# A change to a kernel

A Trainium2 kernel in raw Bass. Each change is traced through the code before it is run; then its result is given, and at the end why.

## The inputs

From the reference program:

~~~python
kernel_name = 'mk_lm_tower_d1_tok_ids2048_r4_d1a29d'
~~~

The reference program's inputs, by name, type and shape:

~~~text
x: int32 [8, 512]
L0_tok_emb_table: float32 [50257, 128]
L0_tok_conv_w: float32 [128, 128, 3]
L0_tok_conv_b: float32 [128]
L0_tok_spos0: float32 [128, 128]
L0_tok_spos1: float32 [128, 128]
L0_attn_w_qkv: float32 [1536, 512]
L0_attn_w_proj: float32 [512, 512]
L0_ffn_gate_w: float32 [512, 8]
L0_ffn_w1: float32 [8, 512, 256]
L0_ffn_b1: float32 [8, 256]
L0_ffn_w2: float32 [8, 256, 512]
L0_ffn_b2: float32 [8, 512]
L0_ffn_shared_w1: float32 [512, 512]
L0_ffn_shared_b1: float32 [512]
L0_ffn_shared_w2: float32 [512, 512]
L0_ffn_shared_b2: float32 [512]
~~~

## The kernel

This version passes the check below. Parts that the changes do not touch are left out, as marked.

~~~python
from contextlib import ExitStack
import numpy as np
import concourse.bass as bass
from concourse import mybir
P = 128
ALU = mybir.AluOpType
ACT = mybir.ActivationFunctionType
AX = mybir.AxisListType.X
F32 = mybir.dt.float32
F16 = mybir.dt.float16
BF16 = mybir.dt.bfloat16
I32 = mybir.dt.int32
B, T = 8, 512
CH = 128
N = 4 * CH
C = T
H, DH = 16, 32
NT, KT = N // P, C // P
G, HG = 4, 4
E_, HID = 8, 256
SH = 512
# ... lines 22 to 32 left out
def build(nc, ids, emb, pe_tab, conv_w, conv_b, spos0, spos1, wqkv, wproj, gate_w, w1, b1, w2, b2,
          sw1, sb1, sw2, sb2, ident_in, mask_in, maskT_in, tri_in, lanes_in, out):
    h1_dram = nc.dram_tensor("h1_rows", [B * N, C], F32, kind="Internal").ap()
    x2_dram = nc.dram_tensor("x2_rows", [B * N, 2 * C], F16, kind="Internal").ap()
# ... lines 37 to 40 left out
def attention_phase(nc, ids, emb, pe_tab, conv_w, conv_b, spos0, spos1, wqkv, wproj,
                    ident_in, mask_in, maskT_in, h1_dram, x2_dram, qk_dram):
    ctx = ExitStack()
    with ctx:
        def sb(name, shape, dt):
            return ctx.enter_context(nc.sbuf_tensor(name, shape, dt))
        def ps(name, shape, dt):
            return ctx.enter_context(nc.psum_tensor(name, shape, dt))
        def sem(name):
            return ctx.enter_context(nc.semaphore(name))
# ... lines 51 to 121 left out
        loaded = sem("loaded")
# ... lines 123 to 129 left out
        def signal(name, per, giver):
            given[giver].append(sem(name))
            return given[giver][-1], per
# ... lines 133 to 192 left out
        def until(eng, signal, b, k):
            s, per = signal
            eng.wait_ge(s, b * per + k + 1)
            if eng in (nc.gpsimd, nc.sync) and not isinstance(b, int):
                eng.sem_inc(passed, 1)
# ... lines 198 to 323 left out
        def _(pool):
# ... lines 325 to 333 left out
            for t in range(B * NT):
                nc.gpsimd.indirect_dma_start(
                    out=emb_all[:, t, :], out_offset=None, in_=emb,
                    in_offset=bass.IndirectOffsetOnAxis(ap=idx[:, t:t + 1], axis=0)).then_inc(gathered, 16)
# ... lines 338 to 340 left out
            def to_integers(rows, asked, given_, b, rs):
                for r in rs:
                    until(pool, asked, b, r + 1)
                    nc.gpsimd.tensor_scalar(rows.xqi[:, r, :], rows.hc[:, r, :], ROUND, None,
                                            ALU.subtract).then_inc(given_[0], 1)
            def parts_of(b, n):
                g, w = n // 2, n % 2
                until(pool, part_step, b, n + 1)
                nc.gpsimd.tensor_tensor(parts[:, g // 2, w, 1, g % 2, :], qk32[:, w, :], parts[:, g // 2, w, 0, g % 2, :],
                                        ALU.subtract).then_inc(parts_ready[0], 1)
# ... lines 351 to 356 left out
            def group_at(b, g, back):
# ... lines 358 to 363 left out
                nc.gpsimd.tensor_tensor(mr2[:, :, :], mr[:, :, :], m, ALU.subtract).then_inc(max_step[0], 1)
# ... lines 365 to 377 left out
            def halves(b, r):
# ... lines 379 to 385 left out
                nc.gpsimd.tensor_tensor(x2p[:, r % 2, 1, :], x2[:, r, :], x2p[:, r % 2, 0, :],
                                        ALU.subtract).then_inc(x2p_ready[0], 1)
# ... lines 388 to 396 left out
        def _(act):
            start_at_one(act, "act")
            act.wait_ge(consts_set, 5)
            act.wait_ge(loaded, 16 * 11)
# ... lines 401 to 408 left out
            def tokens_at(b, hs):
# ... lines 410 to 416 left out
                if hs == 18:
                    full(b, T_CONV)
                    nc.scalar.activation(h[:, 2, PAD:], ps_f[:, :], ACT.Identity,
                                         bias=convb[:, 0:1]).then_inc(h_ready[0], 1)
# ... lines 421 to 425 left out
                if hs in (27, 28):
                    if hs == 27:
                        until(act, fvar_ready, b, 1)
                    for r in range(2 * hs - 54, 2 * hs - 52):
                        nc.scalar.activation(fr.hc[:, r, :], h[:, r, PAD:], ACT.Identity,
                                             bias=fr.negmean[:, r:r + 1]).then_inc(fc_ready[0], 1)
            def q_at(b, hs):
                if hs in (1, 2):
                    if hs == 1:
                        until(act, ff_ready, b, 1)
                    for r in range(2 * hs - 2, 2 * hs):
                        nc.scalar.activation(fr.hc[:, r, :], fr.hc[:, r, :], ACT.Copy, bias=ROUND,
                                             scale=fr.fscale[:, r:r + 1]).then_inc(fq_ready[0], 1)
# ... lines 439 to 450 left out
            def v_at(b, hs, tokens):
                if hs in range(1, 1 + NT):
# ... lines 453 to 458 left out
                    nc.scalar.activation(V[:, i, :], ps_f[:, :], ACT.Copy,
                                         scale=vstep[:, i:i + 1]).then_inc(v_ready[0], 1)
            def maxima_at(b, g, i, q):
                pass
            def group_at(b, g, back):
# ... lines 464 to 466 left out
                nc.scalar.copy(mT[:, :], ps_b[:, :].bitcast(F16)[:, 0:N]).then_inc(mT_ready[0], 1)
            def scores_at(b, k, q, tail=False):
# ... lines 469 to 474 left out
                nc.scalar.activation(pT[:, k % 2, 2 * q:2 * q + 2, 0:w], ps_s2[:, :, 0:w], ACT.Exp,
                                     scale=escale[:, 0:1]).then_inc(p_ready[0], 1)
            def back_at(b, hs, alone):
# ... lines 478 to 481 left out
                if hs in (8, 9):
                    if hs == 8:
                        until(act, bf_ready, b, 1)
                    for r in range(2 * hs - 16, 2 * hs - 14):
                        nc.scalar.activation(bk.hc[:, r, :], bk.hc[:, r, :], ACT.Copy, bias=ROUND,
                                             scale=bk.fscale[:, r:r + 1]).then_inc(bq_ready[0], 1)
# ... lines 488 to 492 left out
        def _(dve):
            start_at_one(dve, "dve")
            nw = [0]
            def wlink(ins):
                nw[0] += 1
                ins.then_inc(w_step, 1)
                dve.wait_ge(w_step, nw[0])
            dve.wait_ge(loaded, 16 * 11)
# ... lines 501 to 504 left out
            for t in range(2):
                nc.vector.tensor_reduce(wsum[:, t:t + 1], wstage[:, :, cols[t]], axis=mybir.AxisListType.XY,
                                        op=ALU.add, apply_absolute_value=True).then_inc(w_summed, 1)
# ... lines 508 to 518 left out
            dve.wait_ge(gathered, 16 * B * NT)
# ... lines 520 to 522 left out
            def less_maximum(b, use, src):
                nc.vector.tensor_reduce(cmax[:, :], src, axis=AX, op=ALU.max).then_inc(tok_step[0], 1)
                until(dve, tok_step, b, 3 * use + 1)
                nc.vector.tensor_tensor(xs[:, :, :], src, cmax[:, :].unsqueeze(2).to_broadcast([P, NT, CH]),
                                        ALU.subtract).then_inc(xs_ready[0], 1)
            def normalised(b, use):
                until(dve, ex_ready, b, use + 1)
                nc.vector.tensor_reduce(csum[:, :], xs[:, :, :], axis=AX, op=ALU.add).then_inc(tok_step[0], 1)
                until(dve, tok_step, b, 3 * use + 2)
                nc.vector.reciprocal(crec[:, :], csum[:, :]).then_inc(tok_step[0], 1)
# ... lines 533 to 538 left out
            def largest(b, rows, asked, rs):
                for r in rs:
                    until(dve, asked, b, r + 1)
                    last = nc.vector.tensor_reduce(rows.amax[:, r:r + 1], rows.hc[:, r, :], axis=AX, op=ALU.max,
                                                   apply_absolute_value=True)
                return last
            def statistic(b, rows, src, r, asked, n, step):
                until(dve, asked, b, n)
                nc.vector.bn_stats(rows.stats[:, r, :], src).then_inc(step[0], 1)
            def aggregate(b, rows, step, n, given_):
# ... lines 549 to 552 left out
                last.then_inc(step[0], 1)
                until(dve, step, b, n + 1)
                nc.vector.tensor_scalar(rows.negmean[:, :], rows.mv[:, :, 0], -1.0, None, ALU.mult)
                nc.vector.tensor_scalar(rows.vare[:, :], rows.mv[:, :, 1], EPS, None, ALU.add).then_inc(given_[0], 1)
            def tokens_at(b, hs):
                if hs == 15:
                    nc.vector.scalar_tensor_tensor(x_tm[:, :, :], emb_all[:, bass.ds(b * NT, NT), :],
                                                   float(np.sqrt(np.float32(CH))), pe_tm[:, :, :],
                                                   ALU.mult, ALU.add).then_inc(x_ready[0], 1)
# ... lines 562 to 581 left out
                if hs == 30:
# ... lines 583 to 588 left out
                    nc.vector.reciprocal(fr.arec[:, :], fr.aval[:, :]).then_inc(fr_step[0], 1)
# ... lines 590 to 624 left out
            def scores_at(b, s, q, tail=False):
                if s % NT == 0 and q == 1 and not (at_start(b) and s == 0):
                    seq, g = (b, s // NT) if s else (b - 1, G)
                    until(dve, pv_done, seq, NT * g)
                    nc.vector.reciprocal(rden[:, :], ps_den[:, :]).then_inc(norm_step[0], 1)
                    until(dve, norm_step, seq, g)
                    nc.vector.tensor_tensor(oT[:, g - 1, :], ps_o[:, :], rden[:, :], ALU.mult).then_inc(o_normed[0], 1)
            def back_at(b, hs, alone):
# ... lines 633 to 636 left out
                if hs == 7:
# ... lines 638 to 641 left out
                    nc.vector.reciprocal(bk.arec[:, :], bk.aval[:, :]).then_inc(bk_step[0], 1)
# ... lines 643 to 646 left out
                if hs in range(14, 14 + NT):
# ... lines 648 to 651 left out
                    nc.vector.scalar_tensor_tensor(h1[:, i, :], ps_b[:, :], bk.astep[:, i:i + 1], h1[:, i, :],
                                                   ALU.mult, ALU.add).then_inc(h1_ready[0], 1)
# ... lines 654 to 658 left out
                if hs in (20, 21):
# ... lines 660 to 663 left out
                    for r in range(2 * hs - 40, 2 * hs - 38):
                        nc.vector.tensor_scalar(x2[:, r, :], h1[:, r, :], bk.mv[:, r, 0:1], bk.rstd[:, r:r + 1],
                                                ALU.subtract, ALU.mult).then_inc(x2_ready[0], 1)
            sequences(dve, maxima_at, scores_at, v_at, q_at, tokens_at, back_at, group_at)
        @block.tensor
        def _(pe):
# ... lines 670 to 811 left out
            def back_at(b, hs, alone):
# ... lines 813 to 830 left out
                else:
                    i = u - B_PROJ
                    for k in range(KT):
                        last = nc.tensor.matmul(ps_b[:, :], bk.xqT[:, k, i * P:(i + 1) * P], wq[:, k, 3 * C:],
                                                start=(k == 0), stop=(k == KT - 1))
                last.then_inc(back_full[0], 1)
            sequences(pe, maxima_at, scores_at, v_at, q_at, tokens_at, back_at, group_at)
def ffn_phase(nc, ident_in, tri_in, lanes_in, gate_w, w1, b1, w2, b2, sw1, sb1, sw2, sb2, h1_dram, x2_dram, out):
    TT = B * N // P
    TILES = 2 * TT + E_
# ... lines 841 to 847 stand in the diff
    y_dram = nc.dram_tensor("expert_rows", [TILES * P, C], F32, kind="Internal").ap()
    ctx = ExitStack()
    with ctx:
        def sb(name, shape, dt):
            return ctx.enter_context(nc.sbuf_tensor(name, shape, dt))
        def sem(name):
            return ctx.enter_context(nc.semaphore(name))
# ... lines 855 to 861 left out
        ew = sb("f_ew", [P, E_, WROW], I32)
        sw1p = sb("f_sw1p", [P, KT, 2, SH], F16)
        sw2p = sb("f_sw2p", [P, FS, 2, C], F16)
        gwp = sb("f_gwp", [P, KT, 2, E_], F16)
        gws = sb("f_gws", [P, KT, E_], F32)
        sb1c = sb("f_sb1c", [P, FS], F32)
        sb2r = sb("f_sb2r", [P, C], F32)
        b2r = sb("f_b2r", [P, E_, C], F32)
        base = sb("f_base", [P, NT, C], F32)
# ... lines 871 to 886 stand in the diff
        act_h = sb("f_act", [P, 2, N], F32)
        gp = sb("f_gp", [P, FS, 2, N], F16)
        L = sb("f_L", [P, TT, E_], F32)
        eqs = sb("f_eqs", [P, TT, E_], F32)
# ... lines 891 to 918 left out
        wcur = big[:, 0:2 * WROW].bitcast(I32).rearrange("p (z w) -> p z w", z=2)
        ga = act_h[:, :, :].rearrange("p a n -> p (a n)").rearrange("p (z f n) -> p z f n", z=D, f=FE)
        gq = gp[:, 0:2, :, :].rearrange("p f a n -> p (f a n)").rearrange("p (z f a n) -> p z f a n", z=D, f=FE, a=2)
        yt = big[:, 4608:4608 + D * C].rearrange("p (z c) -> p z c", z=D)
        yg = ew[:, 0:5, :].rearrange("p e w -> p (e w)").bitcast(F32)[:, 0:D * 2 * C].rearrange(
            "p (z k c) -> p z k c", z=D, k=2)
        bt = h1t
        PS = ctx.enter_context(nc.psum_tensor("f_ps", [P, 8, 512], F32))
        loaded = sem("f_loaded")
        gated = sem("f_gated")
        set_up = sem("f_set_up")
        cast = sem("f_cast")
        passed = sem("f_passed")
        max_ready = sem("f_max_ready")
        all_max = sem("f_all_max")
# ... lines 934 to 939 stand in the diff
        route_dve = sem("f_route_dve")
        route_act = sem("f_route_act")
        given = {"pe": [], "act": [], "dve": [], "pool": [], "sp": []}
        def signal(name, per, giver):
            s = sem(name)
            if giver is None:
                return s, per, 0
            given[giver].append(s)
            return s, per, 1
        x2_loaded = signal("f_x2_loaded", 16, "sp")
        h1_loaded = signal("f_h1_loaded", 16, "sp")
        tr_done = signal("f_tr_done", KT, "pe")
# ... lines 952 to 954 left out
        lg_read = signal("f_lg_read", 1, "dve")
        up_done = signal("f_up_done", FS, "pe")
        gelu_done = signal("f_gelu_done", FS, "act")
        ghi_done = signal("f_ghi_done", FS, "pool")
        glo_done = signal("f_glo_done", FS, "dve")
        down_done = signal("f_down_done", NT, "pe")
# ... lines 961 to 966 stand in the diff
        c_tr = signal("c_tr", 1, "pe")
        c_xT = signal("c_xT", 1, "act")
        c_w1 = signal("c_w1", 1, "dve")
        c_w2 = signal("c_w2", 1, "dve")
        c_up = signal("c_up", 1, "pe")
        c_gelu = signal("c_gelu", 1, "act")
        c_hi = signal("c_hi", 1, "act")
        c_lo = signal("c_lo", 1, "dve")
        c_down = signal("c_down", 1, "pe")
        c_y = signal("c_y", 1, "dve")
# ... lines 977 to 982 left out
        def start_at_one(eng, giver):
            for s in given[giver]:
                eng.sem_inc(s, 1)
        def until(eng, signal, b, k):
            s, per, start = signal
            eng.wait_ge(s, b * per + k + start)
            if eng in (nc.gpsimd, nc.sync) and not isinstance(b, int):
                eng.sem_inc(passed, 1)
        def weights(row):
            w1v = row[:, 0:W1N // 2].bitcast(F16).rearrange("p (k a n) -> p k a n", k=KT, a=2)
            w2v = row[:, W1N // 2:(W1N + W2N) // 2].bitcast(F16).rearrange("p (f a n) -> p f a n", f=FE, a=2)
            b1v = row[:, (W1N + W2N) // 2:WROW].bitcast(F32)
            return w1v, w2v, b1v
        def tile(t, z):
            return t + z // D, z % D
        def in_steps(eng, step):
            for k in (-2, -1, 0):
                step(0, k, True, False)
            with eng.Fori(0, TILES // D - 1) as t:
                for k in range(1, D + 1):
                    step(t, k, False, False)
# ... lines 1004 to 1042 stand in the diff
                    sp.dma_start(y_dram[bass.ds((D * t + z) * P, P), :], yt[:, z, :]).then_inc(c_store[z][0], 16)
            until(sp, base_stored, B, 0)
            with sp.Fori(0, TT // D) as t:
                for z in range(D):
                    until(sp, d_store[z], t, 0)
                    sp.dma_start(bt[:, z, :], base_dram[bass.ds((D * t + z) * P, P), :]).then_inc(d_base[z][0], 16)
                for z in range(D):
                    until(sp, d_done[z], t, 1)
                    sp.dma_start(out[bass.ds((D * t + z) * P, P), :], bt[:, z, :]).then_inc(d_store[z][0], 16)
            for z in range(D):
                until(sp, c_store[z], TILES // D, 0)
                until(sp, d_store[z], TT // D, 0)
        @block.gpsimd
        def _(pool):
            start_at_one(pool, "pool")
            nc.gpsimd.iota(part[:, :], pattern=[[0, 1]], base=0, channel_multiplier=1,
# ... lines 1059 to 1077 stand in the diff
                nc.gpsimd.indirect_dma_start(
                    out=xg[:, z, :], out_offset=None, in_=x2_dram,
                    in_offset=bass.IndirectOffsetOnAxis(ap=now[:, z:z + 1], axis=0)).then_inc(c_gather[z][0], 16)
            pool.wait_ge(set_up, 3)
            pool.wait_ge(routed, 2)
            for z in range(D):
                gather(0, z)
            with pool.Fori(0, TILES // D) as t:
# ... lines 1086 to 1090 left out
            with pool.Fori(0, TT // D) as t:
                for z in range(D):
# ... lines 1093 to 1096 left out
                    for k in range(2):
                        nc.gpsimd.indirect_dma_start(
                            out=yg[:, z, k, :], out_offset=None, in_=y_dram,
                            in_offset=bass.IndirectOffsetOnAxis(ap=now2[:, z, k:k + 1], axis=0)
                        ).then_inc(d_gather[z][0], 16)
            for z in range(D):
                pool.wait_ge(c_gather[z][0], 16 * (TILES // D + 1))
        @block.scalar
# ... lines 1105 to 1132 stand in the diff
                until(act, c_tr, D * t, z + 1)
                nc.scalar.copy(xgT[:, z % 2, :, :, :].rearrange("p k a n -> p (k a n)"),
                               PS[:, z % 2, :].bitcast(F16)).then_inc(c_xT[0], 1)
            def gelus(t, z):
                expert = act.value_load(texp_i[0:1, bass.ds(D * t + z, 1)], min_val=0, max_val=E_ - 1)
# ... lines 1138 to 1148 stand in the diff
                if k >= -1 and (not last or k + 1 < D):
                    gelus(*tile(t, k + 1))
            act.wait_ge(routed, 2)
            in_steps(act, step)
        @block.vector
        def _(dve):
            start_at_one(dve, "dve")
            n = [0]
            def link(ins):
                n[0] += 1
                ins.then_inc(vstep, 1)
                dve.wait_ge(vstep, n[0])
# ... lines 1161 to 1226 stand in the diff
                return ap.unsqueeze(2).to_broadcast([P, TT, E_])
            for e in range(E_):
                nc.vector.memset(prior[:, e:e + 1], float(E_ - e)).then_inc(vstep, 1)
            n[0] += E_
            dve.wait_ge(vstep, n[0])
            pr = prior[:, :].unsqueeze(1).to_broadcast([P, TT, E_])
            for k, src in enumerate((L, L2)):
                link(nc.vector.tensor_reduce(v12[:, k, :], src[:, :, :], axis=AX, op=ALU.max))
                link(nc.vector.tensor_tensor(eqs[:, :, :], src[:, :, :], bc(v12[:, k, :]), ALU.is_equal))
# ... lines 1236 to 1240 left out
            nc.vector.tensor_tensor(dlt[:, :], v12[:, 1, :], v12[:, 0, :], ALU.subtract).then_inc(routed, 1)
            nc.vector.tensor_tensor(both[:, :, :], oh[:, 0, :, :], oh[:, 1, :, :], ALU.add).then_inc(route_dve, 1)
# ... lines 1243 to 1279 left out
            last.then_inc(route_dve, 1)
            link(nc.vector.tensor_tensor(tsel[:, :, 0:E_ - 1], lanes[:, 0:TILES].unsqueeze(2).to_broadcast([P, TILES, E_ - 1]),
                                         tend[:, tc, 0:E_ - 1].unsqueeze(1).to_broadcast([P, TILES, E_ - 1]), ALU.is_ge))
            link(nc.vector.tensor_reduce(texp[:, :], tsel[:, :, 0:E_ - 1], axis=AX, op=ALU.add))
            link(nc.vector.tensor_copy(texp_i[:, :], texp[:, :]))
            dve.wait_ge(route_pe, 2)
            link(nc.vector.tensor_copy(tok_f[:, :], PS[:, 2, 0:TILES]))
            link(nc.vector.scalar_tensor_tensor(tok_f[:, :], PS[:, 2, TILES:2 * TILES], float(P), tok_f[:, :], ALU.mult, ALU.add))
            nc.vector.tensor_copy(tok_i[:, 0:TILES], tok_f[:, :]).then_inc(routed, 1)
            dve.wait_ge(route_act, 1)
            link(nc.vector.tensor_scalar(gate[:, 0, :], exd[:, :], 1.0, None, ALU.add))
            link(nc.vector.reciprocal(gate[:, 0, :], gate[:, 0, :]))
            link(nc.vector.tensor_tensor(gate[:, 1, :], exd[:, :], gate[:, 0, :], ALU.mult))
# ... lines 1293 to 1312 stand in the diff
                if not last or k + 2 < D:
                    load_w(*tile(t, k + 2), 0, None if k < 0 else c_up, *tile(t, k))
                if k >= 0 and (not last or k < D):
                    low(*tile(t, k))
# ... lines 1317 to 1322 stand in the diff
                for z in range(D):
                    until(dve, d_gather[z], t, 32)
                    until(dve, d_base[z], t, 16)
                    nc.vector.scalar_tensor_tensor(bt[:, z, :], yg[:, z, 0, :], gate[:, 0, bass.ds(D * t + z, 1)],
                                                   bt[:, z, :], ALU.mult, ALU.add).then_inc(d_acc[0], 1)
                    until(dve, d_acc, D * t, z + 1)
                    nc.vector.scalar_tensor_tensor(bt[:, z, :], yg[:, z, 1, :], gate[:, 1, bass.ds(D * t + z, 1)],
                                                   bt[:, z, :], ALU.mult, ALU.add).then_inc(d_done[z][0], 1)
        @block.tensor
        def _(pe):
            start_at_one(pe, "pe")
            PAIRS = ((0, 0), (0, 1), (1, 0))
# ... lines 1335 to 1341 stand in the diff
                        for a in range(2):
# ... lines 1343 to 1351 stand in the diff
                        for xa, wa in PAIRS:
                            last = nc.tensor.matmul(PS[:, 5, i * E_:(i + 1) * E_], xT[:, k, xa, i * P:(i + 1) * P],
                                                    gwp[:, k, wa, :], start=(m == 0), stop=(m == 3 * KT - 1))
                            m += 1
                last.then_inc(lg_done[0], 1)
                for f in range(FS):
                    if f == 1:
                        until(pe, lg_read, b, 1)
                    if f >= 2:
                        until(pe, gelu_done, b, f - 1)
                    m = 0
                    for k in range(KT):
                        for xa, wa in PAIRS:
                            last = nc.tensor.matmul(PS[:, 4 + f % 2, :], sw1p[:, k, wa, f * P:(f + 1) * P], xT[:, k, xa, :],
# ... lines 1366 to 1376 stand in the diff
                        for ga_, wa in PAIRS:
                            last = nc.tensor.matmul(PS[:, 6 + i % 2, :], gp[:, f, ga_, i * P:(i + 1) * P], sw2p[:, f, wa, :],
# ... lines 1379 to 1384 stand in the diff
            nc.tensor.matmul(PS[:, 1, 0:TT * E_], ones[:, :], te, start=True, stop=True).then_inc(route_pe, 1)
            pe.wait_ge(route_dve, 3)
            for m in range(2 * TT):
                last = nc.tensor.matmul(PS[:, 2, 0:2 * TILES], lo_hot[:, m, :], hi_hot[:, m, :, :].rearrange("p a m -> p (a m)"),
# ... lines 1389 to 1391 left out
            def turn(t, z):
                until(pe, c_gather[z], t, 16)
                for k in range(KT):
                    for a in range(2):
                        q = (2 * k + a) * P
                        last = nc.tensor.transpose(PS[:, z % 2, :].bitcast(F16)[:, q:q + P],
                                                   xg[:, z, a * C + k * P:a * C + (k + 1) * P], ident[:, :])
                last.then_inc(c_tr[0], 1)
# ... lines 1400 to 1424 left out
            def step(t, k, first, last):
                if not last or k + 2 < D:
                    turn(*tile(t, k + 2))
                if k >= -1 and (not last or k + 1 < D):
                    up(*tile(t, k + 1), k < 1)
                if k >= 1:
                    down(*tile(t, k - 1))
# ... lines 1432 to 1478 left out
~~~

## The check

Each version is built for the chip and then run in the instruction-level simulator with its race detector on. The run must end, and the outputs must be finite and agree with the reference within bounds. A version can fail by a data race, a semaphore race, a deadlock, NaN or inf, wrong values, a read of memory that it has not written, or a refusal by the build. The simulator fills memory that was never written with NaN and refuses most reads of bytes that still belong to an earlier tile. The race detector takes semaphore waits and drains, with what follows from them, as order. Queue order serves between TensorE's matmuls and transposes, except in the row-tile case below; on another engine it does not order a compute instruction's write after an earlier compute instruction's read, whatever the distance. It also counts as data races, when nothing orders them, two engines on one PSUM bank and 32-partition quadrant, reads included; two matmuls from different row tiles of one tiling mode into one bank and quadrant; and two Pool instructions in which different Q7 cores both read or both write the same 16 partitions, the cores being counted from each operand's start partition. A wait on an engine's compute instruction covers its earlier compute instructions. Most reads of SBUF or PSUM bytes last written under another tensor's name are refused, padding included.

## Change 1, to the kernel above

~~~diff
--- before.py
+++ after.py
@@ -841,7 +841,10 @@
     FS = SH // P
     FE = HID // P
     W1N, W2N = KT * 2 * HID, FE * 2 * C
-    WROW = (W1N + W2N) // 2 + FE
+    WB1 = (W1N + W2N) // 2
+    WDOWN, WHUP, WYDN = WB1 + FE, WB1 + FE + 1, WB1 + FE + 2
+    WROW = WB1 + FE + 3
+    assert B == E_
     D = 4
     TOP = 2.0 ** 10
     base_dram = nc.dram_tensor("base_rows", [B * N, C], F32, kind="Internal").ap()
@@ -871,16 +874,24 @@
         big = sb("f_big", [P, 8704], F32)
         lo_hot = big[:, 0:4096].bitcast(BF16).rearrange("p (n m) -> p n m", m=P)
         hi_hot = big[:, 4096:8704].bitcast(BF16).rearrange("p (n a m) -> p n a m", a=2, m=TILES)
-        wmax = sb("f_wmax", [P, 8], F32)
-        wall = sb("f_wall", [P, 8], F32)
-        wpow = sb("f_wpow", [P, 8], F32)
-        wup = sb("f_wup", [P, 8], F32)
-        wdown = sb("f_wdown", [P, 8], F32)
-        hb = sb("f_hb", [P, 2], F32)
-        hpow = sb("f_hpow", [P, 2], F32)
-        hup = sb("f_hup", [P, 2], F32)
-        hdn = sb("f_hdn", [P, 2], F32)
-        ydn = sb("f_ydn", [P, 2], F32)
+        wmax = sb("f_wmax", [P, 4], F32)
+        wall = sb("f_wall", [P, 4], F32)
+        wpow = sb("f_wpow", [P, 4], F32)
+        wup = sb("f_wup", [P, 4], F32)
+        wdown = sb("f_wdown", [P, 4], F32)
+        hb = sb("f_hb", [P, 1], F32)
+        hpow = sb("f_hpow", [P, 1], F32)
+        hup = sb("f_hup", [P, 1], F32)
+        hdn = sb("f_hdn", [P, 1], F32)
+        ydn = sb("f_ydn", [P, 1], F32)
+        emax = sb("f_emax", [P, 3], F32)
+        eall = sb("f_eall", [P, 3], F32)
+        epow = sb("f_epow", [P, 3], F32)
+        eup = sb("f_eup", [P, 3], F32)
+        edown = sb("f_edown", [P, 3], F32)
+        ehb = sb("f_ehb", [P, 1], F32)
+        ehup = sb("f_ehup", [P, 1], F32)
+        ehdn = sb("f_ehdn", [P, 1], F32)
         x2t = sb("f_x2t", [P, NT, 2 * C], F16)
         h1t = sb("f_h1t", [P, NT, C], F32)
         xT = sb("f_xT", [P, KT, 2, N], F16)
@@ -934,6 +945,7 @@
         vstep = sem("f_vstep")
         scaled = sem("f_scaled")
         high_ready = sem("f_high_ready")
+        b1_loaded = sem("f_b1_loaded")
         stage_free = sem("f_stage_free")
         routed = sem("f_routed")
         route_pe = sem("f_route_pe")
@@ -961,6 +973,13 @@
         h1b_done = signal("f_h1b_done", NT, "pool")
         base_done = signal("f_base_done", NT, "dve")
         base_stored = signal("f_base_stored", 16, "sp")
+        e_loaded = signal("e_loaded", 32, "sp")
+        e_max = signal("e_max", 1, "dve")
+        e_all = signal("e_all", 1, "pool")
+        e_step = signal("e_step", 6, "dve")
+        e_scaled = signal("e_scaled", 1, "dve")
+        e_high = signal("e_high", 2, "act")
+        e_low = signal("e_low", 1, "dve")
         c_now = signal("c_now", 1, "pool")
         d_now = signal("d_now", 1, "pool")
         c_gather = [signal("c_gather%d" % z, 16, None) for z in range(D)]
@@ -1004,39 +1023,50 @@
             for k in range(1, D + 1):
                 step(TILES // D - 1, k, False, True)
         block = ctx.enter_context(nc.Block())
-        stage = {0: big[:, 0:8192].rearrange("p (e k n) -> p e k n", e=E_, k=KT),
-                 1: big[:, 0:8192].rearrange("p (e f n) -> p e f n", e=E_, f=FE),
-                 2: big[:, 0:KT * SH].rearrange("p (k n) -> p k n", k=KT),
-                 3: big[:, KT * SH:KT * SH + FS * C].rearrange("p (f n) -> p f n", f=FS),
-                 4: gws[:, :, :]}
+        stage_sw1 = big[:, 0:KT * SH].rearrange("p (k n) -> p k n", k=KT)
+        stage_sw2 = big[:, KT * SH:KT * SH + FS * C].rearrange("p (f n) -> p f n", f=FS)
+        e0 = KT * SH + FS * C
+        stage_e = (big[:, e0:e0 + KT * HID].rearrange("p (k n) -> p k n", k=KT),
+                   big[:, e0 + KT * HID:e0 + KT * HID + FE * C].rearrange("p (f n) -> p f n", f=FE))
+        def in_turns(eng, turn):
+            turn(0, True, False)
+            with eng.Fori(1, B - 1) as b:
+                turn(b, False, False)
+            turn(B - 1, False, True)
         @block.sync
         def _(sp):
             start_at_one(sp, "sp")
             for dst, src in ((identf[:, :], ident_in), (trif[:, :], tri_in), (lanes[:, :], lanes_in),
                              (gws[:, :, :], gate_w.rearrange("(k p) e -> p k e", p=P)),
-                             (sb1c[:, :], sb1), (ew[:, :, WROW - FE:].bitcast(F32), b1),
+                             (sb1c[:, :], sb1),
+                             (stage_sw1, sw1.rearrange("(k p) n -> p k n", p=P)),
+                             (stage_sw2, sw2.rearrange("(f p) n -> p f n", p=P))):
+                sp.dma_start(dst, src).then_inc(loaded, 16)
+            def load_x2(b):
+                sp.dma_start(x2t[:, :, :],
+                             x2_dram[bass.ds(b * N, N), :].rearrange("(i p) c -> p i c", p=P)).then_inc(x2_loaded[0], 16)
+            load_x2(0)
+            for dst, src in ((ew[:, :, WB1:WB1 + FE].bitcast(F32), b1),
                              (sb2r[:, :], sb2.rearrange("(a n) -> a n", a=1).to_broadcast([P, C])),
                              (b2r[:, :, :].rearrange("p e n -> p (e n)"),
                               b2.rearrange("(a e) n -> a (e n)", a=1).to_broadcast([P, E_ * C]))):
-                sp.dma_start(dst, src).then_inc(loaded, 16)
-            for e in range(E_):
-                sp.dma_start(stage[0][:, e, :, :], w1[e, :, :].rearrange("(k p) n -> p k n", p=P)).then_inc(gated, 16)
-            sp.wait_ge(stage_free, 1)
-            for e in range(E_):
-                sp.dma_start(stage[1][:, e, :, :], w2[e, :, :].rearrange("(f p) n -> p f n", p=P)).then_inc(gated, 16)
-            sp.wait_ge(stage_free, 2)
-            sp.dma_start(stage[2], sw1.rearrange("(k p) n -> p k n", p=P)).then_inc(gated, 16)
-            sp.dma_start(stage[3], sw2.rearrange("(f p) n -> p f n", p=P)).then_inc(gated, 16)
-            with sp.Fori(0, B) as b:
-                until(sp, tr_done, b, 0)
-                sp.dma_start(x2t[:, :, :],
-                             x2_dram[bass.ds(b * N, N), :].rearrange("(i p) c -> p i c", p=P)).then_inc(x2_loaded[0], 16)
-                until(sp, base_done, b, 0)
+                sp.dma_start(dst, src).then_inc(b1_loaded, 16)
+            def turn(b, first, last):
+                if not first:
+                    until(sp, base_done, b - 1, NT)
                 sp.dma_start(h1t[:, :, :],
                              h1_dram[bass.ds(b * N, N), :].rearrange("(i p) c -> p i c", p=P)).then_inc(h1_loaded[0], 16)
+                if not first:
+                    until(sp, e_low, b - 1, 1)
+                sp.dma_start(stage_e[0], w1[bass.ds(b, 1), :, :].rearrange("o (k p) n -> p (o k) n", p=P)).then_inc(e_loaded[0], 16)
+                sp.dma_start(stage_e[1], w2[bass.ds(b, 1), :, :].rearrange("o (f p) n -> p (o f) n", p=P)).then_inc(e_loaded[0], 16)
+                if not last:
+                    until(sp, tr_done, b, KT)
+                    load_x2(b + 1)
                 until(sp, base_done, b, NT)
                 sp.dma_start(base_dram[bass.ds(b * N, N), :].rearrange("(i p) c -> p i c", p=P),
                              base[:, :, :]).then_inc(base_stored[0], 16)
+            in_turns(sp, turn)
             with sp.Fori(0, TILES // D) as t:
                 for z in range(D):
                     until(sp, c_y, D * t, z + 1)
@@ -1059,19 +1089,22 @@
                            allow_small_or_imprecise_dtypes=True).then_inc(set_up, 1)
             nc.gpsimd.memset(ones[:, :], 1.0).then_inc(set_up, 1)
             nc.gpsimd.memset(tok_i[:, TILES:], 0).then_inc(set_up, 1)
-            for k, (c0, c1) in enumerate(((0, 1), (1, 2), (2, 7))):
-                pool.wait_ge(max_ready, k + 1)
-                nc.gpsimd.partition_all_reduce(wall[:, c0:c1], wmax[:, c0:c1], P,
-                                               bass.bass_isa.ReduceOp.max).then_inc(all_max, 1)
-            pool.wait_ge(loaded, 16 * 8)
+            pool.wait_ge(max_ready, 1)
+            nc.gpsimd.partition_all_reduce(wall[:, :], wmax[:, :], P, bass.bass_isa.ReduceOp.max).then_inc(all_max, 1)
+            pool.wait_ge(b1_loaded, 16 * 3)
             pool.wait_ge(route_dve, 1)
-            with pool.Fori(0, B) as b:
+            def turn(b, first, last):
                 until(pool, h1_loaded, b, 16)
                 for f in range(FS):
                     nc.gpsimd.tensor_tensor(h1t[:, f, :], h1t[:, f, :], sb2r[:, :], ALU.add).then_inc(h1b_done[0], 1)
                     until(pool, gelu_done, b, f + 1)
-                    nc.gpsimd.tensor_scalar(gp[:, f, 0, :], act_h[:, f % 2, :], hup[:, 1:2], None,
+                    nc.gpsimd.tensor_scalar(gp[:, f, 0, :], act_h[:, f % 2, :], hup[:, 0:1], None,
                                             ALU.mult).then_inc(ghi_done[0], 1)
+                    if f == 1:
+                        until(pool, e_max, b, 1)
+                        nc.gpsimd.partition_all_reduce(eall[:, :], emax[:, :], P,
+                                                       bass.bass_isa.ReduceOp.max).then_inc(e_all[0], 1)
+            in_turns(pool, turn)
             def gather(t, z):
                 nc.gpsimd.tensor_copy(now[:, z:z + 1], tok_i[:, bass.ds(D * t + z, 1)]).then_inc(c_now[0], 1)
                 until(pool, c_now, D * t, z + 1)
@@ -1105,28 +1138,31 @@
         def _(act):
             start_at_one(act, "act")
             act.wait_ge(scaled, 1)
-            for e in range(E_):
-                nc.scalar.activation(weights(ew[:, e, :])[0][:, :, 0, :], stage[0][:, e, :, :], ACT.Copy,
-                                     scale=wup[:, 0:1]).then_inc(high_ready, 1)
-            act.wait_ge(scaled, 2)
-            for e in range(E_):
-                nc.scalar.activation(weights(ew[:, e, :])[1][:, :, 0, :], stage[1][:, e, :, :], ACT.Copy,
-                                     scale=wup[:, 1:2]).then_inc(high_ready, 1)
-            act.wait_ge(scaled, 3)
-            for dst, src, col in ((sw1p[:, :, 0, :], stage[2], 2), (sw2p[:, :, 0, :], stage[3], 3), (gwp[:, :, 0, :], stage[4], 4)):
+            for dst, src, col in ((gwp[:, :, 0, :], gws[:, :, :], 2), (sw1p[:, :, 0, :], stage_sw1, 0),
+                                  (sw2p[:, :, 0, :], stage_sw2, 1)):
                 nc.scalar.activation(dst, src, ACT.Copy, scale=wup[:, col:col + 1]).then_inc(high_ready, 1)
-            act.wait_ge(loaded, 16 * 8)
-            with act.Fori(0, B) as b:
+            def columns(b):
                 for k in (0, 2):
                     until(act, tr_done, b, k + 1)
                     nc.scalar.copy(xT[:, k, :, :].rearrange("p a n -> p (a n)"),
                                    PS[:, k, :].bitcast(F16)).then_inc(xT_even[0], 1)
+            def turn(b, first, last):
+                if first:
+                    columns(0)
                 for f in range(FS):
                     until(act, up_done, b, f + 1)
-                    if f >= 2:
+                    if f >= 2 or not first:
                         until(act, glo_done, b, f - 1)
                     nc.scalar.activation(act_h[:, f % 2, :], PS[:, 4 + f % 2, :], ACT.Gelu, bias=sb1c[:, f:f + 1],
-                                         scale=wdown[:, 2:3]).then_inc(gelu_done[0], 1)
+                                         scale=wdown[:, 0:1]).then_inc(gelu_done[0], 1)
+                if not last:
+                    columns(b + 1)
+                until(act, e_scaled, b, 1)
+                row = ew[:, bass.ds(b, 1), :].rearrange("p o w -> p (o w)")
+                for k in range(2):
+                    nc.scalar.activation(weights(row)[k][:, :, 0, :], stage_e[k], ACT.Copy,
+                                         scale=eup[:, k:k + 1]).then_inc(e_high[0], 1)
+            in_turns(act, turn)
             act.wait_ge(routed, 1)
             nc.scalar.activation(exd[:, :], dlt[:, :], ACT.Exp).then_inc(route_act, 1)
             def rows_out(t, z):
@@ -1138,11 +1174,12 @@
                 until(act, c_up, D * t, z + 1)
                 for f in range(FE):
                     last = nc.scalar.activation(ga[:, z, f, :], PS[:, 2 + z % 2, f * P:(f + 1) * P], ACT.Gelu,
-                                                bias=ew[:, bass.ds(expert, 1), WROW - FE + f].bitcast(F32),
-                                                scale=wdown[:, 0:1])
+                                                bias=ew[:, bass.ds(expert, 1), WB1 + f].bitcast(F32),
+                                                scale=ew[:, bass.ds(expert, 1), WDOWN].bitcast(F32))
                 last.then_inc(c_gelu[0], 1)
                 until(act, c_gelu, D * t, z + 1)
-                nc.scalar.activation(gq[:, z, :, 0, :], ga[:, z, :, :], ACT.Copy, scale=hup[:, 0:1]).then_inc(c_hi[0], 1)
+                nc.scalar.activation(gq[:, z, :, 0, :], ga[:, z, :, :], ACT.Copy,
+                                     scale=ew[:, bass.ds(expert, 1), WHUP].bitcast(F32)).then_inc(c_hi[0], 1)
             def step(t, k, first, last):
                 if not last or k + 2 < D:
                     rows_out(*tile(t, k + 2))
@@ -1161,66 +1198,90 @@
             def powers(src, pw):
                 link(nc.vector.tensor_scalar(pw, src, 2.0 ** -100, None, ALU.max))
                 link(nc.vector.tensor_scalar(pw.bitcast(I32), pw.bitcast(I32), 0x7F800000, None, ALU.bitwise_and))
-            def scales(k, c0, c1):
-                dve.wait_ge(all_max, k)
-                powers(wall[:, c0:c1], wpow[:, c0:c1])
-                link(nc.vector.reciprocal(wup[:, c0:c1], wpow[:, c0:c1]))
-                link(nc.vector.tensor_scalar(wup[:, c0:c1], wup[:, c0:c1], TOP, None, ALU.mult))
-                nc.vector.tensor_scalar(wdown[:, c0:c1], wpow[:, c0:c1], 1.0 / TOP, None, ALU.mult).then_inc(scaled, 1)
-            def largest(src, col, axis=mybir.AxisListType.XY):
-                return nc.vector.tensor_reduce(wmax[:, col:col + 1], src, axis=axis, op=ALU.max, apply_absolute_value=True)
-            dve.wait_ge(loaded, 16 * 8)
+            def largest(dst, src, axis=mybir.AxisListType.XY):
+                return nc.vector.tensor_reduce(dst, src, axis=axis, op=ALU.max, apply_absolute_value=True)
+            dve.wait_ge(loaded, 16 * 7)
             nc.vector.tensor_copy(ident[:, :], identf[:, :])
             nc.vector.tensor_copy(tri[:, :], trif[:, :]).then_inc(cast, 1)
-            for k in range(2):
-                dve.wait_ge(gated, 16 * E_ * (k + 1))
-                largest(big[:, 0:8192], k, AX).then_inc(max_ready, 1)
-                scales(k + 1, k, k + 1)
-                for e in range(E_):
-                    dve.wait_ge(high_ready, k * E_ + e + 1)
-                    w = weights(ew[:, e, :])[k]
-                    last = nc.vector.scalar_tensor_tensor(w[:, :, 1, :], stage[k][:, e, :, :], wup[:, k:k + 1],
-                                                          w[:, :, 0, :], ALU.mult, ALU.subtract)
-                last.then_inc(stage_free, 1)
-            dve.wait_ge(gated, 16 * (2 * E_ + 2))
-            largest(stage[2], 2)
-            largest(stage[3], 3)
-            largest(stage[4], 4)
-            largest(ew[:, :, WROW - FE:WROW].bitcast(F32), 5)
-            largest(sb1c[:, :], 6, AX).then_inc(max_ready, 1)
-            scales(3, 2, 7)
-            for col, (dst, src) in ((2, (sw1p, stage[2])), (3, (sw2p, stage[3])), (4, (gwp, stage[4]))):
-                dve.wait_ge(high_ready, 2 * E_ + col - 1)
-                last = nc.vector.scalar_tensor_tensor(dst[:, :, 1, :], src, wup[:, col:col + 1], dst[:, :, 0, :],
-                                                      ALU.mult, ALU.subtract)
-            last.then_inc(stage_free, 1)
-            link(nc.vector.scalar_tensor_tensor(hb[:, 0:1], wall[:, 0:1], float(C), wall[:, 5:6], ALU.mult, ALU.add))
-            link(nc.vector.scalar_tensor_tensor(hb[:, 1:2], wall[:, 2:3], float(C), wall[:, 6:7], ALU.mult, ALU.add))
+            for col, src in enumerate((stage_sw1, stage_sw2, gws[:, :, :])):
+                largest(wmax[:, col:col + 1], src)
+            largest(wmax[:, 3:4], sb1c[:, :], AX).then_inc(max_ready, 1)
+            dve.wait_ge(all_max, 1)
+            powers(wall[:, :], wpow[:, :])
+            link(nc.vector.reciprocal(wup[:, :], wpow[:, :]))
+            link(nc.vector.tensor_scalar(wup[:, :], wup[:, :], TOP, None, ALU.mult))
+            nc.vector.tensor_scalar(wdown[:, :], wpow[:, :], 1.0 / TOP, None, ALU.mult).then_inc(scaled, 1)
+            for n_, (dst, src, col) in enumerate(((gwp, gws[:, :, :], 2), (sw1p, stage_sw1, 0), (sw2p, stage_sw2, 1))):
+                dve.wait_ge(high_ready, n_ + 1)
+                nc.vector.scalar_tensor_tensor(dst[:, :, 1, :], src, wup[:, col:col + 1], dst[:, :, 0, :],
+                                               ALU.mult, ALU.subtract).then_inc(stage_free, 1)
+            dve.wait_ge(scaled, 1)
+            link(nc.vector.scalar_tensor_tensor(hb[:, :], wall[:, 0:1], float(C), wall[:, 3:4], ALU.mult, ALU.add))
             powers(hb[:, :], hpow[:, :])
             link(nc.vector.reciprocal(hup[:, :], hpow[:, :]))
             link(nc.vector.tensor_scalar(hup[:, :], hup[:, :], 2.0 ** 14, None, ALU.mult))
             link(nc.vector.tensor_scalar(hdn[:, :], hpow[:, :], 2.0 ** -14, None, ALU.mult))
-            link(nc.vector.tensor_tensor(ydn[:, 0:1], hdn[:, 0:1], wdown[:, 1:2], ALU.mult))
-            nc.vector.tensor_tensor(ydn[:, 1:2], hdn[:, 1:2], wdown[:, 3:4], ALU.mult).then_inc(route_dve, 1)
+            nc.vector.tensor_tensor(ydn[:, :], hdn[:, :], wdown[:, 1:2], ALU.mult).then_inc(route_dve, 1)
             dve.wait_ge(route_dve, 1)
-            with dve.Fori(0, B) as b:
+            dve.wait_ge(b1_loaded, 16 * 3)
+            def columns(b):
                 for k in (1, 3):
                     until(dve, tr_done, b, k + 1)
                     nc.vector.tensor_copy(xT[:, k, :, :].rearrange("p a n -> p (a n)"),
                                           PS[:, k, :].bitcast(F16)).then_inc(xT_odd[0], 1)
+            def expert_scales(b, row):
+                n = [0]
+                def step(ins):
+                    n[0] += 1
+                    ins.then_inc(e_step[0], 1)
+                    until(dve, e_step, b, n[0])
+                f = row.bitcast(F32)
+                until(dve, e_all, b, 1)
+                step(nc.vector.tensor_scalar(epow[:, :], eall[:, :], 2.0 ** -100, None, ALU.max))
+                nc.vector.scalar_tensor_tensor(ehb[:, :], eall[:, 0:1], float(C), eall[:, 2:3], ALU.mult, ALU.add)
+                step(nc.vector.tensor_scalar(epow[:, :].bitcast(I32), epow[:, :].bitcast(I32), 0x7F800000, None, ALU.bitwise_and))
+                nc.vector.tensor_scalar(edown[:, :], epow[:, :], 1.0 / TOP, None, ALU.mult)
+                nc.vector.reciprocal(eup[:, :], epow[:, :])
+                step(nc.vector.tensor_scalar(ehb[:, :], ehb[:, :], 2.0 ** -100, None, ALU.max))
+                nc.vector.tensor_scalar(f[:, WDOWN:WDOWN + 1], epow[:, 0:1], 1.0 / TOP, None, ALU.mult)
+                step(nc.vector.tensor_scalar(eup[:, :], eup[:, :], TOP, None, ALU.mult))
+                step(nc.vector.tensor_scalar(ehb[:, :].bitcast(I32), ehb[:, :].bitcast(I32), 0x7F800000, None, ALU.bitwise_and))
+                nc.vector.tensor_scalar(ehdn[:, :], ehb[:, :], 2.0 ** -14, None, ALU.mult)
+                step(nc.vector.reciprocal(ehup[:, :], ehb[:, :]))
+                nc.vector.tensor_scalar(f[:, WHUP:WHUP + 1], ehup[:, :], 2.0 ** 14, None, ALU.mult)
+                nc.vector.tensor_tensor(f[:, WYDN:WYDN + 1], ehdn[:, :], edown[:, 1:2], ALU.mult).then_inc(e_scaled[0], 1)
+            def turn(b, first, last):
+                row = ew[:, bass.ds(b, 1), :].rearrange("p o w -> p (o w)")
+                if first:
+                    columns(0)
                 until(dve, lg_done, b, 1)
                 nc.vector.tensor_scalar(L[:, bass.ds(b * NT, NT), :], PS[:, 5, 0:NT * E_].rearrange("p (i e) -> p i e", e=E_),
-                                        wdown[:, 4:5], None, ALU.mult).then_inc(lg_read[0], 1)
+                                        wdown[:, 2:3], None, ALU.mult).then_inc(lg_read[0], 1)
+                until(dve, e_loaded, b, 32)
+                for k in range(2):
+                    largest(emax[:, k:k + 1], stage_e[k])
+                largest(emax[:, 2:3], row[:, WB1:WB1 + FE].bitcast(F32), AX).then_inc(e_max[0], 1)
                 for f in range(FS):
                     until(dve, ghi_done, b, f + 1)
-                    nc.vector.scalar_tensor_tensor(gp[:, f, 1, :], act_h[:, f % 2, :], hup[:, 1:2], gp[:, f, 0, :],
+                    nc.vector.scalar_tensor_tensor(gp[:, f, 1, :], act_h[:, f % 2, :], hup[:, 0:1], gp[:, f, 0, :],
                                                    ALU.mult, ALU.subtract).then_inc(glo_done[0], 1)
-                until(dve, base_stored, b, 0)
+                if not last:
+                    columns(b + 1)
+                expert_scales(b, row)
+                if not first:
+                    until(dve, base_stored, b, 0)
                 for i in range(NT):
                     until(dve, down_done, b, i + 1)
                     until(dve, h1b_done, b, i + 1)
-                    nc.vector.scalar_tensor_tensor(base[:, i, :], PS[:, 6 + i % 2, :], ydn[:, 1:2], h1t[:, i, :],
+                    nc.vector.scalar_tensor_tensor(base[:, i, :], PS[:, 6 + i % 2, :], ydn[:, 0:1], h1t[:, i, :],
                                                    ALU.mult, ALU.add).then_inc(base_done[0], 1)
+                until(dve, e_high, b, 2)
+                for k in range(2):
+                    w = weights(row)[k]
+                    ins = nc.vector.scalar_tensor_tensor(w[:, :, 1, :], stage_e[k], eup[:, k:k + 1], w[:, :, 0, :],
+                                                         ALU.mult, ALU.subtract)
+                ins.then_inc(e_low[0], 1)
+            in_turns(dve, turn)
             until(dve, lg_read, B, 0)
             dve.wait_ge(set_up, 3)
             def bc(ap):
@@ -1293,20 +1354,23 @@
             dve.wait_ge(routed, 2)
             def load_w(t, z, which, used, tu, zu):
                 expert = dve.value_load(texp_i[0:1, bass.ds(D * t + z, 1)], min_val=0, max_val=E_ - 1)
-                a, c = ((0, W1N // 2), (W1N // 2, (W1N + W2N) // 2))[which]
+                a, c = ((0, W1N // 2), (W1N // 2, WROW))[which]
                 if used is not None:
                     until(dve, used, D * tu, zu + 1)
                 nc.vector.tensor_copy(wcur[:, z % 2, a:c], ew[:, bass.ds(expert, 1), a:c].rearrange("p o w -> p (o w)")
                                       ).then_inc((c_w1, c_w2)[which][0], 1)
             def low(t, z):
                 until(dve, c_hi, D * t, z + 1)
-                nc.vector.scalar_tensor_tensor(gq[:, z, :, 1, :], ga[:, z, :, :], hup[:, 0:1], gq[:, z, :, 0, :],
+                until(dve, c_w2, D * t, z + 1)
+                nc.vector.scalar_tensor_tensor(gq[:, z, :, 1, :], ga[:, z, :, :],
+                                               wcur[:, z % 2, WHUP:WHUP + 1].bitcast(F32), gq[:, z, :, 0, :],
                                                ALU.mult, ALU.subtract).then_inc(c_lo[0], 1)
             def rows(t, z):
                 expert = dve.value_load(texp_i[0:1, bass.ds(D * t + z, 1)], min_val=0, max_val=E_ - 1)
                 until(dve, c_down, D * t, z + 1)
                 until(dve, c_store[z], t, 0)
-                nc.vector.scalar_tensor_tensor(yt[:, z, :], PS[:, 4 + z % 2, :], ydn[:, 0:1],
+                nc.vector.scalar_tensor_tensor(yt[:, z, :], PS[:, 4 + z % 2, :],
+                                               wcur[:, z % 2, WYDN:WYDN + 1].bitcast(F32),
                                                b2r[:, bass.ds(expert, 1), :].rearrange("p o n -> p (o n)"),
                                                ALU.mult, ALU.add).then_inc(c_y[0], 1)
             def step(t, k, first, last):
@@ -1317,6 +1381,8 @@
                 if k >= 1:
                     rows(*tile(t, k - 1))
                 if k >= -1 and (not last or k + 1 < D):
+                    if k >= 1:
+                        until(dve, c_y, D * tile(t, k - 1)[0], tile(t, k - 1)[1] + 1)
                     load_w(*tile(t, k + 1), 1, None if k < 1 else c_down, *tile(t, k - 1))
             in_steps(dve, step)
             with dve.Fori(0, TT // D) as t:
@@ -1335,7 +1401,7 @@
             pe.wait_ge(set_up, 3)
             pe.wait_ge(cast, 1)
             pe.wait_ge(stage_free, 3)
-            with pe.Fori(0, B) as b:
+            def columns(b):
                 until(pe, x2_loaded, b, 16)
                 for k in range(KT):
                     for i in range(NT):
@@ -1343,9 +1409,13 @@
                             last = nc.tensor.transpose(PS[:, k, :].bitcast(F16)[:, a * N + i * P:a * N + (i + 1) * P],
                                                        x2t[:, i, a * C + k * P:a * C + (k + 1) * P], ident[:, :])
                     last.then_inc(tr_done[0], 1)
+            def turn(b, first, last_turn):
+                if first:
+                    columns(0)
                 until(pe, xT_even, b, 2)
                 until(pe, xT_odd, b, 2)
-                until(pe, gelu_done, b, 0)
+                if not first:
+                    until(pe, gelu_done, b, 0)
                 for i in range(NT):
                     m = 0
                     for k in range(KT):
@@ -1366,11 +1436,11 @@
                                                     start=(m == 0), stop=(m == 3 * KT - 1))
                             m += 1
                     last.then_inc(up_done[0], 1)
+                if not last_turn:
+                    columns(b + 1)
                 until(pe, glo_done, b, FS)
                 for i in range(NT):
-                    if i < 2:
-                        until(pe, base_done, b, 0)
-                    else:
+                    if i >= 2 or not first:
                         until(pe, base_done, b, i - 1)
                     m = 0
                     for f in range(FS):
@@ -1379,6 +1449,7 @@
                                                     start=(m == 0), stop=(m == 3 * FS - 1))
                             m += 1
                     last.then_inc(down_done[0], 1)
+            in_turns(pe, turn)
             pe.wait_ge(route_dve, 2)
             te = both[:, :, :].rearrange("p t e -> p (t e)")
             nc.tensor.matmul(PS[:, 0, 0:TT * E_], tri[:, :], te, start=True, stop=True)
~~~

### Trace

1. Hunks in order.
 - Constants: `WROW` goes from `WB1 + FE` to `WB1 + FE + 3`, adding `WDOWN`, `WHUP` and `WYDN`, and `assert B == E_`.
 - Tiles: the w/h scale tiles shrink; `emax` through `ehdn` are new.
 - Semaphores: `b1_loaded` and seven `e_*` signals.
 - Setup: `stage` becomes `stage_sw1`, `stage_sw2`, `stage_e`, all in `big`; `in_turns` is new.
 - SP: shared weights first, expert b's weights in turn b, x2 prefetched.
 - Pool: one shared max reduce, and one reduce per turn.
 - ACT: `columns(b+1)` after the gelus, and per-expert high parts.
 - ACT, tile phase: scales come from `ew`.
 - DVE: shared scales, `expert_scales`, low parts.
 - DVE, tile phase: `low` and `rows` read `wcur`; waits on `c_w2` and `c_y` are added.
 - PE: `columns(b+1)` between the up and down matmuls.

2. Sizes. W1N = 4·2·256 = 2048, W2N = 2·2·512 = 2048, WB1 = 2048, WROW = 2053. `wcur` takes 4106 words of `big`, below `yt` at 4608. `yg` needs 4096 words of 5·2053. `stage_e` occupies 4096..6143 of 8704. The scale tiles fall from 50 to 43 words and `ew` grows 96 bytes, so net growth is small. Odd row starts stay multiples of 4 bytes, which the Trainium skill's SBUF page accepts for 2- and 4-byte operands.

3. Setup counts. Seven DMAs increment `loaded` and DVE waits 16·7; three increment `b1_loaded`, and Pool and DVE wait 48. ACT loses its `loaded` wait, but `act.wait_ge(scaled, 1)` follows DVE's wait on all seven loads. `max_ready`, `all_max` and `scaled` each have one increment. ACT increments `high_ready` for gwp, sw1p, sw2p, and DVE consumes 1, 2, 3 in the same order with columns 2, 0, 1. `stage_free` reaches 3, as PE expects. `hb` reads columns 0 and 3, which are sw1 and sb1; `ydn` uses column 1, sw2; L uses column 2, the gate. These agree.

4. Can the SP turn deadlock? Turn 0: h1(0), w1[0], w2[0], wait for `tr_done` 4+1, x2(1), wait for base, store. PE turn 0 runs `columns(0)`, logits, ups, then `columns(1)`, which needs x2(1); SP reaches that load after only `tr_done` of 0. Middle turn b=3: PE at `columns(4)` needs x2(4). SP needs base(2), `e_low`(2) and `tr_done`(3) for it. `tr_done`(3) came in PE's turn 2, and base(2) needs down(2), issued by PE before turn 3. `e_low`(2) needs `e_high`(2), where ACT waits on `tr_done`(3) and `e_scaled`(2). None of these waits for `columns(4)`. Turn 7 skips the prefetch. No cycle.

5. Can the Pool reduce block? At f=1 it waits for `e_max`, which DVE raises after `lg_done` and `e_loaded` and before its glo loop. Neither depends on Pool's f=1 work in that turn. ACT's f=2 waits for glo 1, which needs only ghi 1. DVE waits for `e_all` after the glo loop, and Pool's f=2 and f=3 come after its reduce without needing DVE to reach `expert_scales`. Closed.

6. `act_h` reuse. In turn b≥1, f=0 waits `glo_done` ≥ 4b. The counter starts at 1, so f=2 of b-1 is complete, the last user of slot 0. f=1 waits 4b+1, covering f=3. The ghi reads precede these through DVE's wait.

7. PSUM. Banks 0–3 are rewritten by `columns(b+1)` after PE waited `xT_even` and `xT_odd` of b. Bank 5 for logits waits `gelu_done` 4b+1, all gelus of b-1; f=1 waits `lg_read`. Banks 6/7: i=0 waits `base_done` 4b, covering i=2 of b-1, the last user of bank 6; i=1 waits 4b+1, covering i=3 and bank 7. No bank is shared by two engines unordered.

8. xT and gp overwrites. ACT and DVE copy xT(b+1) after `tr_done`(b+1), whose transposes follow the up matmuls of b on PE; a wait on them covers those reads. Writing gp(b) follows `gelu_done`(b), itself behind `up_done`(b), issued after down(b-1). Ordered.

9. `expert_scales` chain. Six `step` calls match per = 6. `ehb` is written before step 2 and used in step 3, covered by step 2's wait. `eup` reciprocal precedes step 3 and is multiplied in step 4: covered. `edown` and `ehdn` precede step 6 and are used in WYDN afterwards: covered. `ehup` is step 6 itself, waited on before WHUP. `e_scaled` sits on the final instruction and so covers `eup`, WDOWN and WHUP for ACT.

10. Next-turn overwrites. `emax`: Pool's read ends before `e_all`, which DVE waited on. `eall`: Pool waits `e_max`(b+1), later than DVE's reads of b. `eup`: ACT's reads end in `e_high`, which DVE awaited; DVE's own low reads of b come before steps 1 and 2 of b+1, whose waits cover them: the reciprocal follows step 2's wait, so the old reads have ended. `epow`, `edown` and `ehup` likewise follow step 1's wait of b+1.

11. Staging. SP reloads `stage_e` after `e_low`(b-1), which covers DVE's max and low reads and, through `e_high`, ACT's. `w1[bass.ds(b, 1)]` with `(o k)`: o's stride 512·256 equals 4·(128·256), so the merge is regular; w2's 256·512 equals 2·(128·512). Two DMAs per 32 counts, both awaited, with no later one in flight.

12. Other DMA semaphores. x2(b+1) is issued after the transposes of b, hence after x2(b) landed. h1(b) follows base(b-1). Store b follows base(b), for which DVE awaited store b-1 through `base_stored` ≥ 16b+1. No mixed increments.

13. End of the turns. Could `lo_hot` overwrite `stage_e`(7) early? The writers stand in lines left out. The DVE stream shown waits on `vstep` right after the prior memsets, and that covers its last low reads; ACT's were covered by `e_high`. The printed code shows no other writer.

14. Tile phase. `load_w` 1 now copies 1024..2052 as I32, including the three scales. The copy stays I32 to I32, the form that already carried packed float16 pairs exactly. At k=1, DVE does `low(1)`, `rows(0)`, waits `c_y` for tile 0, then loads tile 2 into slot 0. That wait covers the read of WYDN(0) and the earlier read of WHUP(0). At k=0 slot 1 is fresh. At k=4, `tile(t, 3)` stays in t and tile 4 becomes (t+1, 0): still slot 0 against tile 3's slot 1? Correction: tile k+1 = 5 maps to (t+1, 1), slot 1, matching tile 3. `low(k)` waits for `c_w2` of tile k, loaded at step k-1.

15. ACT operands. Scale takes `ew[:, bass.ds(expert, 1), WDOWN]`, shape [P, 1] fp32, the form already used for bias; the Trainium skill's ScalarE page allows per-partition pointers for both. ACT passed `routed` ≥ 2, behind all `expert_scales`. yg overwrites `ew` only in the D phase, whose Pool waits are left out; the new ACT read of WHUP precedes `c_hi`, hence `c_lo`, down and `c_y`.

16. Values. Each expert's up factor TOP/pow pairs with WDOWN = pow/TOP, and WYDN = ehb·2^-14·edown1 undoes WHUP and eup1. High parts stay below 2048, and gelu parts below 2^15, within fp16.

17. Weighing. No fault survives. The riskiest new access is `wcur`'s reload over WYDN of two tiles earlier, closed by `until(dve, c_y, D * tile(t, k - 1)[0], tile(t, k - 1)[1] + 1)`. Residual doubt lies in the builder's handling of dynamic rows as write operands. The forecast is a pass.

Verdict before the run: it passes the check (chance of passing: 82 in 100).

### Result

The version passed the check.

## Why change 1 passed

A near version deadlocked:

~~~text
DeadlockException: Deadlock detected!
simulate(): machine quiescent with 42 timeline(s) still parked — deadlock:
  core 0 I-6243: parked on SemWait { wait: SyncWait { sync_type: semaphore, id: 194, ant_name: Some("f_base_done"), wait_mode: sem_ge_reg, wait_value: None, wait_reg: Some("SP_tmp_6231") }, receive_overhead_ns: 0 }
  core 0 I-6426: parked on SemWait { wait: SyncWait { sync_type: semaphore, id: 182, ant_name: Some("f_h1_loaded"), wait_mode: sem_ge_reg, wait_value: None, wait_reg: Some("Pool_tmp_6423") }, receive_overhead_ns: 8 }
[cut]
~~~

From that version to this one:

~~~diff
--- before.py
+++ after.py
@@ -977,5 +977,5 @@
         e_max = signal("e_max", 1, "dve")
         e_all = signal("e_all", 1, "pool")
-        e_step = signal("e_step", 8, "dve")
+        e_step = signal("e_step", 6, "dve")
         e_scaled = signal("e_scaled", 1, "dve")
         e_high = signal("e_high", 2, "act")
@@ -1362,4 +1362,5 @@
             def low(t, z):
                 until(dve, c_hi, D * t, z + 1)
+                until(dve, c_w2, D * t, z + 1)
                 nc.vector.scalar_tensor_tensor(gq[:, z, :, 1, :], ga[:, z, :, :],
                                                wcur[:, z % 2, WHUP:WHUP + 1].bitcast(F32), gq[:, z, :, 0, :],
@@ -1381,4 +1382,6 @@
                     rows(*tile(t, k - 1))
                 if k >= -1 and (not last or k + 1 < D):
+                    if k >= 1:
+                        until(dve, c_y, D * tile(t, k - 1)[0], tile(t, k - 1)[1] + 1)
                     load_w(*tile(t, k + 1), 1, None if k < 1 else c_down, *tile(t, k - 1))
             in_steps(dve, step)
~~~

The change is easiest to break in the count that `expert_scales` keeps for itself. `until` waits for `b * per + k + start`, so `per` must equal the increments one turn makes; that rule comes from the code. The `step` helper is called six times a turn, and the semaphore starts at 1. With `e_step = signal("e_step", 6, "dve")`, turn b waits for 6b + 2 up to 6b + 7, and each value is reached by the instruction just issued.

The near version declared 8. Turn 0 still works: waits of 2 to 7 against counts of 2 to 7. In turn 1 the first `step` raises the count to 8 but waits for 8 + 1 + 1 = 10. DVE is the only giver and is parked, so nothing can supply the other two. It never reaches turn 1's `base_done` increments.

The message fits: SP is parked on `f_base_done`, likely at `until(sp, base_done, b, NT)` in turn 1, so it never issues h1(2). Pool is parked on `f_h1_loaded`, likely in turn 2. DVE's own wait lies in the cut part, so naming it is an inference from the code.

On a chip. No chip run of this version is shown, and a pass in the simulator leaves that open.

The trace in hindsight. The forecast was right. Step 9 decided it: "Six `step` calls match per = 6" recounts correctly, and this is the number the near version had wrong.

Step 10 is false in one place: "`epow`, `edown` and `ehup` likewise follow step 1's wait of b+1". The `epow` write is step 1's own instruction, so it precedes that wait. Its old reads are ordered by turn b's waits for steps 4 and 6, which come after the reads for `edown`, `eup` and `WDOWN`.

Step 13 names the wrong tile: `lo_hot` is words 0 to 4095 of `big` and ends where `stage_e` begins, while `hi_hot`, words 4096 to 8703, is the one that overlaps it. Its last sentence is false too: the printed `load_w` and `rows` write `wcur` (up to word 4105) and `yt` (from word 4608), which also reach into `stage_e`, though both are DVE writes that come after the turns. Step 13 rested on the left-out writers of `hi_hot`, and step 15 on left-out Pool waits. The pass shows no fault there in the simulator. It also settles there the step 17 doubt over dynamic rows as write operands.

To carry over. When a helper waits on a per-turn semaphore at `b * per + k + start`, count its increments in one turn against `per`, and test turn 1 as well as turn 0, because too large a `per` passes turn 0.
